# A change to a kernel

A Trainium2 kernel in raw Bass. Each change is traced through the code before it is run; then its result is given, and at the end why.

## The inputs

The reference program's inputs, by name, type and shape:

~~~text
x: float32 [3125, 128]
src: int32 [53125]
dst: int32 [53125]
edge_attr_128: float32 [53125, 128]
edge_weight: float32 [53125]
L0_gnn_weight: float32 [128, 128]
L1_gnn_u: float32 [1, 16]
L1_gnn_W1: float32 [272, 128]
L1_gnn_b1: float32 [128]
L1_gnn_g1: float32 [128]
L1_gnn_be1: float32 [128]
L1_gnn_W2: float32 [128, 128]
L1_gnn_b2: float32 [128]
L1_gnn_g2: float32 [128]
L1_gnn_be2: float32 [128]
L1_gnn_W3: float32 [128, 128]
L1_gnn_b3: float32 [128]
~~~

## The kernel

This version passes the check below. Parts that the changes do not touch are left out, as marked.

~~~python
from contextlib import ExitStack
import concourse.bass as bass
from concourse import mybir
F32 = mybir.dt.float32
I32 = mybir.dt.int32
F16 = mybir.dt.float16
ALU = mybir.AluOpType
ACT = mybir.ActivationFunctionType
AX = mybir.AxisListType
P = 128
N_NODES = 3125
N_EDGES = 53125
D = 128
D_U = 16
W = 125
TILES = N_NODES // W
J = 18
WIN = P * J
COLS = TILES * J
ROW = N_EDGES // W
SAMPLE = 25
NS = ROW // SAMPLE
B = TILES + 1
SLOTS = TILES + 1
PARTS = 2
W_SCALE = 4096.0
FIELDS = 2 + PARTS
GROUP = 4
BATCHES = -(-SLOTS // GROUP)
RING = 4
PAIR = 2
FIRST = 5
ON_ACT = 12
STAGES = 4
ROUND = 12582912.0
EPS = 1e-5
FJ = ROW // TILES
assert TILES * W == N_NODES and W * ROW == N_EDGES and FJ * TILES == ROW and NS * SAMPLE == ROW
def wait_count(engine, semaphore, count):
    if isinstance(count, int) and count <= 0:
        return
    engine.wait_ge(semaphore, count)
ARENA = RING * J * D + PAIR * (P * J // 2 + FIELDS * B * J // 2 + J * W) + ON_ACT * W
def gnn(nc, x, src, dst, edge_attr, edge_weight, w0, u, w1, b1, g1, be1, w2, b2, g2, be2, w3, b3, out):
    with ExitStack() as ctx:
        def sb(name, shape, dt=F32):
            return ctx.enter_context(nc.sbuf_tensor(name, shape, dt))
        def bank(name):
            return ctx.enter_context(nc.psum_tensor(name, [P, 512], F32))
        def sem(name):
            return ctx.enter_context(nc.semaphore(name))
# ... lines 52 to 60 left out
        before = sb("before", [P, P], F16)
        ident, ident16 = sb("ident", [P, P]), sb("ident16", [P, P], F16)
        dst_all = sb("dst_all", [W, ROW], I32)
        win_dst = sb("win_dst", [P, TILES, J], I32)
        win_src = sb("win_src", [P, TILES, J], I32)
        win_w = sb("win_w", [P, TILES, J])
        x_sb = sb("x_sb", [W, TILES, D])
        w0_sb, w1x_sb, w1a_sb, w2_sb, w3_sb = (sb(n, [D, D]) for n in ("w0_sb", "w1x_sb", "w1a_sb", "w2_sb", "w3_sb"))
        w1u_sb = sb("w1u_sb", [D_U + 1, D])
        u_col = sb("u_col", [D_U, 1])
        u_rep = sb("u_rep", [D_U + 1, W])
        b2_sb, b3_sb = sb("b2_sb", [1, D]), sb("b3_sb", [1, D])
        g1_sb, be1_sb, g2_sb, be2_sb = (sb(n, [D, 1]) for n in ("g1_sb", "be1_sb", "g2_sb", "be2_sb"))
# ... lines 74 to 82 left out
        dst_lo1 = sb("dst_lo1", [P, TILES, J])
# ... lines 84 to 90 left out
        def carve(parts, shape, dt=F32):
# ... lines 92 to 102 left out
            return flat
        attr = [carve(P, [J * D]) for _ in range(RING)]
        at_rank = [carve(P, [P, J], F16) for _ in range(PAIR)]
        values = [carve(P, [FIELDS, B * J], F16) for _ in range(PAIR)]
        at_node = [carve(P, [J, W]) for _ in range(PAIR)]
        distance = carve(P, [ON_ACT, W])
        assert (TILES - 1) % RING == 0
        taken[0] = J * D
        tgt1h, weighted = [None, None], [None, None]
        tgt1h[0], src1h = carve(P, [W, SLOTS], F16), carve(P, [W, SLOTS], F16)
        weighted[0] = [carve(P, [W, SLOTS], F16) for _ in range(PARTS)]
        assert taken[0] <= RING * J * D
        taken[0] = RING * J * D
        tgt1h[1] = carve(P, [W, SLOTS], F16)
        weighted[1] = [carve(P, [W, SLOTS], F16) for _ in range(PARTS)]
# ... lines 118 to 125 left out
        in_set = [sb(f"in_set{i}", [P, B, J], F16) for i in range(PAIR)]
        count = [sb(f"count{i}", [P, B, J], F16) for i in range(PAIR)]
        own_count = sb("own_count", [P, B, J], F16)
        records = sb("records", [P, TILES + 1, FIELDS, SLOTS], F16)
        agg1 = sb("agg1", [D, TILES, W])
        extra0 = sb("extra0", [P, TILES, D])
        x1_kept = extra0[0:W]
        lo1_now = [sb(f"lo1_now{i}", [P, J]) for i in range(PAIR)]
        cover = sb("cover", [P, 2])
        covered = sb("covered", [P, 2])
        flag_f = sb("flag_f", [1, 2])
        flag = sb("flag", [1, 1], I32)
        x_own = [sb(f"x_own{i}", [W, D]) for i in range(PAIR)]
        agg1_own = sb("agg1_own", [D, W])
        agg0_t = sb("agg0_t", [D, W])
        to_norm = sb("to_norm", [W, STAGES, D])
        normed = sb("normed", [W, STAGES - 1, D])
        turned = sb("turned", [D, STAGES - 1, W])
        result = [sb(f"result{i}", [W, D]) for i in range(PAIR)]
# ... lines 145 to 153 left out
        gen1_ps, gen0_ps = banks[4], banks[5]
        names = """iota ones before ident zeroed eps dst_in sampled below below_n start_sum start_f start bucket_end node_no
            x_in weights_in u_rep setup in_set count base own_count rank at_rank values at_node lo1_now distance at_node_act
            rec_mm agg1_mm records agg1 cover cover_sum flag_f flag
            tgt1h src1h weighted adj_mm adj agg_mm agg0 x_own agg1_own
            layer_mm relu sums stats mean_var std rstd normed turn_mm turned kept
            gen_turn gen_zeroed gen_in gen_x gen_dve gen_at gen_mm gen_step gen_done""".split()
        s = {n: sem(f"s_{n}") for n in names}
        s_out = [sem(f"s_out{i}") for i in range(PAIR)]
        s_window_in = [sem(f"s_window_in{i}") for i in range(2)]
        s_window_w_in = [sem(f"s_window_w_in{i}") for i in range(2)]
        s_attr_in = [sem(f"s_attr_in{i}") for i in range(RING)]
        x_by_tile = x.rearrange("(t w) f -> w t f", w=W)
        out_by_tile = out.rearrange("(t w) f -> t w f", w=W)
        n_weights = 14
        n_setup = 24
        def window(flat, at):
            return flat[bass.ds(at, WIN)].rearrange("(p j) -> p j", j=J)
        def cols(t, g):
            return t[:, bass.ds(g, 1), :].rearrange("p a j -> p (a j)")
        ORDER = [[0, 1, 2, 0, 1, 2, 0], [1, 2, 0, 1, 2, 0, 1]]
        def used_before(p, q):
            line = ORDER[p] + ORDER[1 - p] + ORDER[p][:q]
            return next(k for k in range(1, 2 * BATCHES) if line[-k] == ORDER[p][q])
        def slots_of(q):
            return range(q * GROUP, min((q + 1) * GROUP, SLOTS))
        def edge_windows(engine, step):
            for g in range(FIRST):
                step(g, g % RING)
            with engine.Fori(0, (TILES - FIRST) // RING) as turn:
                for k in range(FIRST, FIRST + RING):
                    step(turn * RING + k, k % RING)
        def tile_steps(engine, step):
            def at(b, p, low):
                step(b, p, low < TILES, max(0, low - TILES), min(low, STAGES))
            for b in range(STAGES):
                at(b, b % 2, b)
            with engine.Fori(STAGES // 2, TILES // 2) as pair:
                for p in range(2):
                    step(pair * 2 + p, p, True, 0, STAGES)
            for b in range(TILES - 1, TILES + STAGES):
                at(b, b % 2, b)
        def load_columns(engine, to, of, part, landed):
            low, high = ((0, FIRST), (FIRST, TILES))[part]
            with engine.Fori(low, high) as g:
                at = engine.value_load(start[0:1, bass.ds(g, 1)], min_val=0, max_val=N_EDGES - WIN)
                engine.dma_start(cols(to, g), window(of, at)).then_inc(landed[part], 16)
        block = ctx.enter_context(nc.Block())
        @block.gpsimd
        def _(pool):
            nc.gpsimd.iota(bucket_no[:], pattern=[[1, B], [0, J]], base=1, channel_multiplier=0,
                           allow_small_or_imprecise_dtypes=True).then_inc(s["iota"], 1)
            nc.gpsimd.iota(threshold[:], pattern=[[W, TILES]], base=0, channel_multiplier=0,
                           allow_small_or_imprecise_dtypes=True).then_inc(s["iota"], 1)
            nc.gpsimd.memset(ones[:], 1.0).then_inc(s["ones"], 1)
            nc.gpsimd.iota(window_no[:], pattern=[[1, TILES], [0, J]], base=0, channel_multiplier=0,
                           allow_small_or_imprecise_dtypes=True).then_inc(s["iota"], 1)
            nc.gpsimd.memset(second_half[:, :, 0:J // 2], 0.0).then_inc(s["iota"], 1)
            nc.gpsimd.iota(second_half[:, :, J // 2:J], pattern=[[-1, TILES], [0, J - J // 2]], base=TILES,
                           channel_multiplier=0, allow_small_or_imprecise_dtypes=True).then_inc(s["iota"], 1)
            nc.gpsimd.memset(scan_mask[:, :, 1:J], 1.0).then_inc(s["iota"], 1)
            nc.gpsimd.memset(scan_mask[:, :, 0:1], 0.0).then_inc(s["iota"], 1)
            nc.gpsimd.memset(before[:], 1.0).then_inc(s["before"], 1)
            pool.wait_ge(s["before"], 1)
            nc.gpsimd.affine_select(out=before[:], in_=before[:], compare_op=ALU.is_ge, fill=0.0, base=-1,
                                    pattern=[[1, P]], channel_multiplier=-1).then_inc(s["before"], 1)
            nc.gpsimd.memset(ident16[:], 0.0).then_inc(s["ident"], 1)
            pool.wait_ge(s["ident"], 1)
            nc.gpsimd.affine_select(out=ident16[:], in_=ident16[:], compare_op=ALU.not_equal, fill=1.0, base=0,
                                    pattern=[[-1, P]], channel_multiplier=1).then_inc(s["ident"], 1)
            pool.wait_ge(s["start"], 1)
            load_columns(pool, win_w, edge_weight, 0, s_window_w_in)
            nc.gpsimd.iota(rank_no[:], pattern=[[1, P], [0, J]], base=1, channel_multiplier=0,
                           allow_small_or_imprecise_dtypes=True).then_inc(s["iota"], 1)
            nc.gpsimd.iota(node_no_f[:], pattern=[[1, W]], base=1, channel_multiplier=0,
                           allow_small_or_imprecise_dtypes=True).then_inc(s["iota"], 1)
            load_columns(pool, win_w, edge_weight, 1, s_window_w_in)
            nc.gpsimd.iota(node_no[:], pattern=[[1, W], [0, SLOTS]], base=0, channel_multiplier=0,
                           allow_small_or_imprecise_dtypes=True).then_inc(s["node_no"], 1)
            nc.gpsimd.memset(ident[:], 0.0).then_inc(s["ident"], 1)
            pool.wait_ge(s["ident"], 3)
            nc.gpsimd.affine_select(out=ident[:], in_=ident[:], compare_op=ALU.not_equal, fill=1.0, base=0,
                                    pattern=[[-1, P]], channel_multiplier=1).then_inc(s["ident"], 1)
            nc.gpsimd.memset(extra0[:], 0.0).then_inc(s["zeroed"], 1)
            nc.gpsimd.memset(records[:, TILES, :, :], 0.0).then_inc(s["zeroed"], 1)
            nc.gpsimd.memset(eps[:], EPS).then_inc(s["eps"], 1)
            pool.wait_ge(s["flag"], 1)
            general = pool.value_load(flag[0:1, 0:1], min_val=0, max_val=P + 1)
            with pool.If(general > 0):
                with pool.Fori(0, TILES) as q:
                    pool.wait_ge(s["gen_in"], 64 * (q + 1))
                    pool.sem_inc(s["gen_turn"], 1)
                    for j in range(FJ):
                        nc.gpsimd.indirect_dma_start(
                            out=gen_x[:, j, :], out_offset=None, in_=x[:, :],
                            in_offset=bass.IndirectOffsetOnAxis(ap=gen_dst[:, j:j + 1], axis=0),
                        ).then_inc(s["gen_x"], 16)
                    pool.wait_ge(s["gen_step"], TILES * (q + 1))
        @block.sync
        def _(sp):
            sp.dma_start(dst_all[:], dst.rearrange("(p c) -> p c", c=ROW)).then_inc(s["dst_in"], 16)
            sp.wait_ge(s["start"], 1)
            def load_features(g, k):
                at = sp.value_load(start[0:1, bass.ds(g, 1)], min_val=0, max_val=N_EDGES - WIN)
                wait_count(sp, s["agg1_mm"], g - RING + 1)
                sp.dma_start(attr[k], edge_attr[bass.ds(at, WIN), :].rearrange("(p j) f -> p (j f)", j=J)) \
                  .then_inc(s_attr_in[k], 16)
            load_columns(sp, win_src, src, 0, s_window_in)
            for k in range(RING):
                load_features(k, k)
            load_columns(sp, win_src, src, 1, s_window_in)
            with sp.Fori(1, TILES // RING) as turn:
                for k in range(RING):
                    load_features(turn * RING + k, k)
            load_features(TILES - 1, 0)
            sp.wait_ge(s["flag"], 1)
            general = sp.value_load(flag[0:1, 0:1], min_val=0, max_val=P + 1)
            with sp.If(general > 0):
                with sp.Fori(0, TILES) as q:
                    for to, of in ((gen_src, src), (gen_dst, dst), (gen_w, edge_weight)):
                        sp.dma_start(to, of.rearrange("(p c) -> p c", c=ROW)[:, bass.ds(q * FJ, FJ)]) \
                          .then_inc(s["gen_in"], 16)
                    sp.dma_start(gen_attr, edge_attr.rearrange("(p c) f -> p c f", c=ROW)[:, bass.ds(q * FJ, FJ), :]) \
                      .then_inc(s["gen_in"], 16)
                    sp.wait_ge(s["gen_step"], TILES * (q + 1))
                    sp.sem_inc(s["gen_turn"], 1)
            def store(b, p, new, lo, hi):
                if hi == STAGES:
                    sp.wait_ge(s["normed"], b)
                    sp.dma_start(out_by_tile[bass.ds(b - STAGES, 1), :, :].rearrange("a w f -> (a w) f"),
                                 result[p][:]).then_inc(s_out[p], 16)
            tile_steps(sp, store)
            sp.wait_ge(s_out[0], 16 * (TILES - TILES // 2))
            sp.wait_ge(s_out[1], 16 * (TILES // 2))
        @block.scalar
        def _(act):
            act.wait_ge(s["start"], 1)
            load_columns(act, win_dst, dst, 0, s_window_in)
            load_columns(act, win_dst, dst, 1, s_window_in)
            act.dma_start(x_sb[:], x_by_tile).then_inc(s["x_in"], 16)
            for to, of in ((w0_sb[:], w0), (w1x_sb[:], w1[0:D, :]), (w1a_sb[:], w1[D:2 * D, :]), (w2_sb[:], w2),
                           (w3_sb[:], w3), (w1u_sb[0:D_U, :], w1[2 * D:2 * D + D_U, :]),
                           (w1u_sb[D_U:D_U + 1, :], b1.rearrange("(a n) -> a n", a=1)),
                           (u_col[:], u.rearrange("a n -> n a")),
                           (b2_sb[:], b2.rearrange("(a n) -> a n", a=1)), (b3_sb[:], b3.rearrange("(a n) -> a n", a=1)),
                           (g1_sb[:], g1.rearrange("(n a) -> n a", a=1)), (be1_sb[:], be1.rearrange("(n a) -> n a", a=1)),
                           (g2_sb[:], g2.rearrange("(n a) -> n a", a=1)), (be2_sb[:], be2.rearrange("(n a) -> n a", a=1))):
                act.dma_start(to, of).then_inc(s["weights_in"], 16)
            act.wait_ge(s["iota"], 9)
            act.wait_ge(s["ones"], 1)
            def keep(g, k):
                p = k % PAIR
                if isinstance(g, int) and g == 0:
                    act.wait_ge(s["setup"], n_setup)
                if isinstance(g, int) and g == FIRST - 1:
                    act.wait_ge(s["setup"], 2 * n_setup)
                wait_count(act, s["distance"], g - PAIR + 1)
                nc.scalar.activation(lo1_now[p][:], cols(dst_lo1, g), ACT.Copy).then_inc(s["lo1_now"], 1)
                act.wait_ge(s["lo1_now"], g + 1)
                wait_count(act, s["at_node_act"], g)
                for j in range(ON_ACT):
                    i = nc.scalar.activation(distance[:, j, :], node_no_f[:], ACT.Abs, scale=-1.0,
                                             bias=lo1_now[p][:, j:j + 1])
                i.then_inc(s["distance"], 1)
                act.wait_ge(s["distance"], g + 1)
                wait_count(act, s["agg1_mm"], g - PAIR + 1)
                nc.scalar.activation(at_node[p][:, 0:ON_ACT, :], distance[:], ACT.Relu, scale=-1.0,
                                     bias=ones[:, 0:1]).then_inc(s["at_node_act"], 1)
                if not (isinstance(g, int) and g == 0):
                    keep_sums(g - 1, 1 - p)
            def keep_sums(g, p):
                act.wait_ge(s["rec_mm"], g + 1)
                by_field = rec_ps[p][:, 0:FIELDS * B].rearrange("p (f b) -> p f b", b=B)
                nc.scalar.activation(
                    records[:, 0:TILES, :, bass.ds(g, 1)].rearrange("p t f a -> p f (t a)"),
                    by_field[:, :, 0:TILES], ACT.Copy).then_inc(s["records"], 1)
                nc.scalar.activation(
                    records[:, bass.ds(g, 1), :, TILES:SLOTS].rearrange("p a f c -> p (a f) c"),
                    by_field[:, :, TILES:B], ACT.Copy).then_inc(s["records"], 1)
                act.wait_ge(s["agg1_mm"], g + 1)
                nc.scalar.activation(cols(agg1, g), agg1_ps[p][:, 0:W], ACT.Copy).then_inc(s["agg1"], 1)
            edge_windows(act, keep)
            keep_sums(TILES - 1, (TILES - 1) % PAIR)
            act.wait_ge(s["flag"], 1)
            general = act.value_load(flag[0:1, 0:1], min_val=0, max_val=P + 1)
            with act.If(general > 0):
                act.wait_ge(s["gen_done"], 1)
            act.wait_ge(s["x_in"], 16)
            act.wait_ge(s["weights_in"], 16 * n_weights)
            act.wait_ge(s["eps"], 1)
            def tile(b, p, new, lo, hi):
                def keep_adj(q):
                    if not new:
                        return
                    k = ORDER[p][q]
                    n = len(slots_of(q)) * W
                    act.wait_ge(s["adj_mm"], BATCHES * b + q + 1)
                    if not isinstance(b, int) or BATCHES * b + q >= used_before(p, q):
                        act.wait_ge(s["agg_mm"], BATCHES * b + q - used_before(p, q) + 1)
                    nc.scalar.activation(adj[k][:, 0:n], adj_ps[k][0:W, 0:n], ACT.Copy).then_inc(s["adj"], 1)
                keep_adj(0)
                if new:
                    wait_count(act, s["agg_mm"], BATCHES * (b - 1))
                    nc.scalar.activation(x_own[p][:], x_sb[:, bass.ds(b, 1), :].rearrange("p a f -> p (a f)"),
                                         ACT.Copy).then_inc(s["x_own"], 1)
                if lo <= 1 < hi:
                    wait_count(act, s["layer_mm"], b - 1)
                    nc.scalar.activation(agg1_own[:], cols(agg1, b - 2), ACT.Copy).then_inc(s["agg1_own"], 1)
                keep_adj(1)
                if hi > 1:
# ... lines 364 to 379 left out
                if low < high:
                    act.wait_ge(s["layer_mm"], b)
                    wait_count(act, s["normed"], b - 1)
                    nc.scalar.activation(to_norm[:, low:high, :], hidden_ps[:, low - 1:high - 1, :], ACT.Relu).then_inc(s["relu"], 1)
                keep_adj(3)
                keep_adj(4)
# ... lines 386 to 392 left out
            tile_steps(act, tile)
        @block.vector
        def _(dve):
            dve.wait_ge(s["dst_in"], 16)
            nc.vector.tensor_copy(sampled[:], dst_all[:].rearrange("p (n s) -> p n s", s=SAMPLE)[:, :, 0]) \
              .then_inc(s["sampled"], 1)
            dve.wait_ge(s["sampled"], 1)
            dve.wait_ge(s["iota"], 2)
            nc.vector.tensor_tensor(below[:], sampled[:].unsqueeze(1).to_broadcast([W, TILES, NS]),
                                    threshold[:].unsqueeze(2).to_broadcast([W, TILES, NS]), ALU.is_lt) \
              .then_inc(s["below"], 1)
            dve.wait_ge(s["below"], 1)
            nc.vector.tensor_reduce(below_n[:], below[:], AX.X, ALU.add).then_inc(s["below_n"], 1)
            dve.wait_ge(s["start_sum"], 1)
            nc.vector.tensor_scalar(start_f[:], start_ps[0:1, 0:TILES], float(SAMPLE), -float(SAMPLE), ALU.mult, ALU.add) \
              .then_inc(s["start_f"], 1)
            dve.wait_ge(s["start_f"], 1)
            nc.vector.tensor_scalar(start[:], start_f[:], 0.0, float(N_EDGES - WIN), ALU.max, ALU.min) \
              .then_inc(s["start"], 1)
            TT, TS, STT = nc.vector.tensor_tensor, nc.vector.tensor_scalar, nc.vector.scalar_tensor_tensor
            def prepare(part, low, high):
                c, fc = slice(low, high), slice(low * J, high * J)
                flat = "p t j -> p (t j)"
                f = [field[:, k, fc].rearrange("p (t j) -> p t j", j=J) for k in range(FIELDS)]
                n = [n_setup * part]
                def done(instruction):
                    n[0] += 1
                    instruction.then_inc(s["setup"], 1)
                def ready():
                    dve.wait_ge(s["setup"], n[0])
                dve.wait_ge(s_window_in[part], 16 * 2 * (high - low))
                done(nc.vector.tensor_copy(dst_f[:, c], win_dst[:, c]))
                done(nc.vector.tensor_copy(src_f[:, c], win_src[:, c]))
                dve.wait_ge(s_window_w_in[part], 16 * (high - low))
                done(TS(w_scaled[:, c], win_w[:, c], W_SCALE, None, ALU.mult))
                ready()
                done(TS(dst_t[:, c], dst_f[:, c], -(W - 1) / 2, 1.0 / W, ALU.add, ALU.mult))
                done(TS(src_t[:, c], src_f[:, c], -(W - 1) / 2, 1.0 / W, ALU.add, ALU.mult))
                done(nc.vector.tensor_copy(f[2], w_scaled[:, c]))
                ready()
                done(TS(dst_t[:, c], dst_t[:, c], ROUND, -ROUND, ALU.add, ALU.add))
                done(TS(src_t[:, c], src_t[:, c], ROUND, -ROUND, ALU.add, ALU.add))
                done(TT(w_rest[:, c], w_scaled[:, c], f[2], ALU.subtract))
                ready()
                done(STT(dst_lo[:, c], dst_t[:, c], -float(W), dst_f[:, c], ALU.mult, ALU.add))
                done(STT(src_lo[:, c], src_t[:, c], -float(W), src_f[:, c], ALU.mult, ALU.add))
                done(TT(valid[:, c], dst_t[:, c], window_no[:, c], ALU.is_equal))
                done(TT(own_tile[:, c], src_t[:, c], window_no[:, c], ALU.is_equal))
                done(nc.vector.tensor_copy(f[3], w_rest[:, c]))
                ready()
                done(nc.vector.tensor_copy(f[0], src_lo[:, c]))
                done(nc.vector.tensor_copy(f[1], dst_lo[:, c]))
                done(STT(dst_lo1[:, c], dst_lo[:, c], 1.0, valid[:, c], ALU.add, ALU.mult))
                done(TT(shift[:, c], own_tile[:, c], second_half[:, c], ALU.mult))
                done(TT(exact[:, c], f[2], f[3], ALU.add))
                ready()
                done(TT(bucket_f[:, c], src_t[:, c], shift[:, c], ALU.add))
                done(TT(exact[:, c], exact[:, c], w_scaled[:, c], ALU.is_equal))
                ready()
                done(TT(exact[:, c], exact[:, c], valid[:, c], ALU.mult))
                ready()
                done(STT(bucket[:, c], bucket_f[:, c], 1.0, valid[:, c], ALU.add, ALU.mult))
                done(nc.vector.tensor_reduce(covered[:, part:part + 1], exact[:, c], AX.XY, ALU.add))
                ready()
                assert n[0] == n_setup * (part + 1)
            nc.vector.memset(bucket[:, TILES, :], 0.0).then_inc(s["bucket_end"], 1)
            dve.wait_ge(s["iota"], 5)
            prepare(0, 0, FIRST)
            def set_one_hot(g, p):
                wait_count(dve, s["values"], g - PAIR + 1)
                wait_count(dve, s["count"], g - PAIR + 1)
                TT(in_set[p][:], cols(bucket, g).unsqueeze(1).to_broadcast([P, B, J]), bucket_no[:], ALU.is_equal) \
                    .then_inc(s["in_set"], 1)
            def set_count(g, p):
                dve.wait_ge(s["in_set"], g + 1)
                wait_count(dve, s["base"], g - PAIR + 1)
                nc.vector.tensor_tensor_scan(
                    count[p][:].rearrange("p b j -> p (b j)"), scan_mask[:].rearrange("p b j -> p (b j)"),
                    in_set[p][:].rearrange("p b j -> p (b j)"), 0.0, ALU.mult, ALU.add).then_inc(s["count"], 1)
            dve.wait_ge(s["iota"], 9)
            dve.wait_ge(s["bucket_end"], 1)
            set_one_hot(0, 0)
            set_count(0, 0)
            def window_step(g, k):
                p = k % PAIR
                dve.wait_ge(s["base"], g + 1)
                wait_count(dve, s["rank"], g)
                TT(own_count[:], base_ps[p][:, 0:B * J].rearrange("p (b j) -> p b j", j=J), in_set[p][:], ALU.mult) \
                    .then_inc(s["own_count"], 1)
                if isinstance(g, int) and g == FIRST - 1:
                    prepare(1, FIRST, TILES)
                set_one_hot(g + 1, 1 - p)
                dve.wait_ge(s["own_count"], g + 1)
                rank = rank_all[:, bass.ds(g * J, J)]
                nc.vector.tensor_reduce(rank, own_count[:].rearrange("p b j -> p j b"), AX.X, ALU.max) \
                    .then_inc(s["rank"], 1)
                wait_count(dve, s["rec_mm"], g - PAIR + 1)
                TT(values[p].rearrange("p f (b j) -> p f b j", j=J),
                   in_set[p][:].unsqueeze(1).to_broadcast([P, FIELDS, B, J]),
                   field[:, :, bass.ds(g * J, J)].unsqueeze(2).to_broadcast([P, FIELDS, B, J]), ALU.mult) \
                    .then_inc(s["values"], 1)
                set_count(g + 1, 1 - p)
                dve.wait_ge(s["rank"], g + 1)
                TT(at_rank[p], rank.unsqueeze(1).to_broadcast([P, P, J]), rank_no[:], ALU.is_equal) \
                    .then_inc(s["at_rank"], 1)
                wait_count(dve, s["agg1_mm"], g - PAIR + 1)
                TT(at_node[p][:, ON_ACT:J, :], node_no_f[:].unsqueeze(1).to_broadcast([P, J - ON_ACT, W]),
                   cols(dst_lo1, g)[:, ON_ACT:J].unsqueeze(2).to_broadcast([P, J - ON_ACT, W]), ALU.is_equal) \
                    .then_inc(s["at_node"], 1)
            edge_windows(dve, window_step)
            def from_records(b, k):
                one = records[:, bass.ds(b, 1), k, :].rearrange("p a c -> p (a c)")
                return one.unsqueeze(1).to_broadcast([P, W, SLOTS])
            def target_one_hot(b, p):
                wait_count(dve, s["adj_mm"], BATCHES * (b - 1))
                TT(tgt1h[p], from_records(b, 1), node_no[:], ALU.is_equal).then_inc(s["tgt1h"], 1)
            def source_one_hot(b):
                wait_count(dve, s["weighted"], PARTS * b)
                TT(src1h, from_records(b, 0), node_no[:], ALU.is_equal).then_inc(s["src1h"], 1)
            def weigh(b, p, k):
                dve.wait_ge(s["src1h"], b + 1)
                wait_count(dve, s["adj_mm"], BATCHES * (b - 1))
                TT(weighted[p][k], src1h, from_records(b, 2 + k), ALU.mult).then_inc(s["weighted"], 1)
            dve.wait_ge(s["weights_in"], 16 * n_weights)
            nc.vector.memset(u_rep[:], 1.0).then_inc(s["u_rep"], 1)
            TT(cover[:, 0:1], covered[:, 0:1], covered[:, 1:2], ALU.add).then_inc(s["cover"], 1)
            dve.wait_ge(s["rank"], TILES)
            nc.vector.tensor_reduce(cover[:, 1:2], rank_all[:], AX.X, ALU.max).then_inc(s["cover"], 1)
            dve.wait_ge(s["u_rep"], 1)
            nc.vector.tensor_copy(u_rep[0:D_U, :], u_col[:].to_broadcast([D_U, W])).then_inc(s["u_rep"], 1)
            dve.wait_ge(s["cover"], 2)
            TS(cover[:, 1:2], cover[:, 1:2], float(P), None, ALU.is_gt).then_inc(s["cover"], 1)
            dve.wait_ge(s["records"], 2 * TILES)
            dve.wait_ge(s["agg1_mm"], TILES - 1)
            dve.wait_ge(s["node_no"], 1)
# ... lines 528 to 539 left out
            dve.wait_ge(s["weighted"], PARTS)
            TT(flag[:], flag_f[:, 0:1], flag_ps[0:1, 1:2], ALU.add).then_inc(s["flag"], 1)
            dve.wait_ge(s["flag"], 1)
            general = dve.value_load(flag[0:1, 0:1], min_val=0, max_val=P + 1)
            PREP, STEP = 3, 6
            with dve.If(general > 0):
                nc.vector.memset(records[:], 0.0).then_inc(s["gen_zeroed"], 1)
                nc.vector.memset(agg1[:], 0.0).then_inc(s["gen_zeroed"], 1)
                dve.wait_ge(s["gen_zeroed"], 2)
                with dve.Fori(0, TILES) as q:
                    at = q * (PREP + STEP * TILES)
                    dve.wait_ge(s["gen_in"], 64 * (q + 1))
                    dve.wait_ge(s["gen_x"], 16 * FJ * (q + 1))
                    TS(gen_dst_f, gen_dst, 1.0, None, ALU.add).then_inc(s["gen_dve"], 1)
                    TS(gen_src_f, gen_src, 1.0, None, ALU.add).then_inc(s["gen_dve"], 1)
                    TT(gen_x, gen_x, gen_w.unsqueeze(2).to_broadcast([W, FJ, D]), ALU.mult).then_inc(s["gen_dve"], 1)
                    with dve.Fori(0, TILES) as t:
                        dve.wait_ge(s["gen_dve"], at + PREP + STEP * t)
                        nodes = node_no_f[0:W, :].unsqueeze(1).to_broadcast([W, FJ, W])
                        TT(gen_at_dst, nodes, gen_dst_f.unsqueeze(2).to_broadcast([W, FJ, W]), ALU.is_equal) \
                            .then_inc(s["gen_dve"], 1)
                        TT(gen_at_src, nodes, gen_src_f.unsqueeze(2).to_broadcast([W, FJ, W]), ALU.is_equal) \
                            .then_inc(s["gen_dve"], 1)
                        dve.wait_ge(s["gen_dve"], at + PREP + STEP * t + 2)
                        TS(gen_dst_f, gen_dst_f, -float(W), None, ALU.add).then_inc(s["gen_dve"], 1)
                        TS(gen_src_f, gen_src_f, -float(W), None, ALU.add).then_inc(s["gen_dve"], 1)
                        dve.wait_ge(s["gen_mm"], q * TILES + t + 1)
                        TT(cols(agg1, t), cols(agg1, t), gen1_ps[:, 0:W], ALU.add).then_inc(s["gen_dve"], 1)
                        TT(cols(extra0, t)[:, 0:W], cols(extra0, t)[:, 0:W], gen0_ps[:, 0:W], ALU.add).then_inc(s["gen_dve"], 1)
                        dve.wait_ge(s["gen_dve"], at + PREP + STEP * t + STEP)
                        dve.sem_inc(s["gen_step"], 1)
                TT(tgt1h[0], from_records(0, 1), node_no[:], ALU.is_equal).then_inc(s["gen_zeroed"], 1)
                for k in range(PARTS):
                    nc.vector.memset(weighted[0][k], 0.0).then_inc(s["gen_zeroed"], 1)
                dve.wait_ge(s["gen_zeroed"], 3 + PARTS)
                dve.sem_inc(s["gen_done"], 1)
            dve.wait_ge(s["x_in"], 16)
            target_one_hot(1, 1)
            def tile(b, p, new, lo, hi):
# ... lines 579 to 587 left out
                if hi > lo:
# ... lines 589 to 597 left out
                    if lo == 0 or hi == STAGES:
                        i.then_inc(s["sums"], 1)
                        dve.wait_ge(s["sums"], b if lo == 0 else b)
                    for k in [k for k in (0, 3, 1, 2) if lo <= k < hi]:
                        if k == max(lo, 1) and k < 3:
# ... lines 603 to 615 left out
                if hi > lo:
                    dve.wait_ge(s["std"], b)
                    nc.vector.reciprocal(rstd[:, lo:hi], std[:, lo:hi]).then_inc(s["rstd"], 1)
                    dve.wait_ge(s["rstd"], b)
                    if hi > 1:
# ... lines 621 to 631 left out
        def _(pe):
            MM = nc.tensor.matmul
# ... lines 634 to 638 left out
            def count_ranks(g, p):
                pe.wait_ge(s["count"], g + 1)
                wait_count(pe, s["own_count"], g - PAIR + 1)
                to = base_ps[p][:, 0:B * J].rearrange("p (b j) -> p b j", j=J)
                MM(to, before[:], count[p][:, :, J - 1:J].to_broadcast([P, B, J]), start=True, stop=False)
                MM(to, ident16[:], count[p][:], start=False, stop=True).then_inc(s["base"], 1)
            count_ranks(0, 0)
            def window_step(g, k):
# ... lines 647 to 656 left out
                pe.wait_ge(s["at_node_act"], g + 1)
                pe.wait_ge(s_attr_in[k], 16 * (g // RING + 1) if isinstance(g, int) else 16 + 4 * (g - k))
                wait_count(pe, s["agg1"], g - PAIR + 1)
                for j in range(J):
# ... lines 661 to 663 left out
            edge_windows(pe, window_step)
            pe.wait_ge(s["cover"], 3)
            MM(flag_ps[:, 0:2], ones[:], cover[:], start=True, stop=True).then_inc(s["cover_sum"], 1)
            pe.wait_ge(s["flag"], 1)
            general = pe.value_load(flag[0:1, 0:1], min_val=0, max_val=P + 1)
            with pe.If(general > 0):
# ... lines 670 to 676 left out
                pe.wait_ge(s["gen_done"], 1)
            pe.wait_ge(s["x_in"], 16)
            pe.wait_ge(s["weights_in"], 16 * n_weights)
            pe.wait_ge(s["u_rep"], 2)
            pe.wait_ge(s["ident"], 4)
            def tile(b, p, new, lo, hi):
                def blocks(q):
                    k = ORDER[p][q]
                    if q == 0:
                        pe.wait_ge(s["tgt1h"], b + 1)
                        pe.wait_ge(s["weighted"], PARTS * (b + 1))
                    if not isinstance(b, int) or BATCHES * b + q >= used_before(p, q):
                        pe.wait_ge(s["adj"], BATCHES * b + q - used_before(p, q) + 1)
                    for c, slot in enumerate(slots_of(q)):
                        for part in range(PARTS):
                            i = MM(adj_ps[k][0:W, c * W:(c + 1) * W], tgt1h[p][:, :, slot],
                                   weighted[p][part][:, :, slot], start=(part == 0), stop=(part == PARTS - 1))
                    i.then_inc(s["adj_mm"], 1)
                def aggregate(t, p, q):
                    pe.wait_ge(s["adj"], BATCHES * t + q + 1)
                    if q == 0:
                        wait_count(pe, s["agg0"], t - 1)
                        pe.wait_ge(s["x_own"], t + 1)
                    for c, slot in enumerate(slots_of(q)):
                        rows = x_sb[:, slot, :] if slot < TILES else x_own[p][:]
                        i = MM(agg0_ps[p][:, 0:W], rows, adj[ORDER[p][q]][:, c * W:(c + 1) * W],
                               start=(slot == 0), stop=(slot == SLOTS - 1))
                    i.then_inc(s["agg_mm"], 1)
# ... lines 705 to 740 left out
_INS = ["x", "src", "dst", "edge_attr_128", "edge_weight", "L0_gnn_weight", "L1_gnn_u", "L1_gnn_W1", "L1_gnn_b1",
        "L1_gnn_g1", "L1_gnn_be1", "L1_gnn_W2", "L1_gnn_b2", "L1_gnn_g2", "L1_gnn_be2", "L1_gnn_W3", "L1_gnn_b3"]
def kernel(**inputs):
# ... lines 744 to 748 left out
    for name in _INS:
        a = np.ascontiguousarray(inputs[name])
        arrays[f"in_{name}"] = a
        args.append(nc.dram_tensor(f"in_{name}", a.shape, mybir.dt.from_np(a.dtype), kind="ExternalInput").ap())
    args.append(nc.dram_tensor("out_0", (N_NODES, D), F32, kind="ExternalOutput").ap())
# ... lines 754 to 756 left out
~~~

## The check

Each version is built for the chip and then run in the instruction-level simulator with its race detector on. The run must end, and the outputs must be finite and agree with the reference within bounds. A version can fail by a data race, a semaphore race, a deadlock, NaN or inf, wrong values, a read of memory that it has not written, or a refusal by the build. The simulator fills memory that was never written with NaN and refuses most reads of bytes that still belong to an earlier tile.

## Change 1, to the kernel above

~~~diff
--- before.py
+++ after.py
@@ -29,8 +29,9 @@
 BATCHES = -(-SLOTS // GROUP)
 RING = 4
 PAIR = 2
-FIRST = 5
-ON_ACT = 12
+PART_ENDS = [3, 9, 25]
+FIRST = PART_ENDS[1]
+ON_ACT = 11
 STAGES = 4
 ROUND = 12582912.0
 EPS = 1e-5
@@ -132,7 +133,7 @@
         x1_kept = extra0[0:W]
         lo1_now = [sb(f"lo1_now{i}", [P, J]) for i in range(PAIR)]
         cover = sb("cover", [P, 2])
-        covered = sb("covered", [P, 2])
+        covered = sb("covered", [P, len(PART_ENDS)])
         flag_f = sb("flag_f", [1, 2])
         flag = sb("flag", [1, 1], I32)
         x_own = [sb(f"x_own{i}", [W, D]) for i in range(PAIR)]
@@ -160,8 +161,8 @@
             gen_turn gen_zeroed gen_in gen_x gen_dve gen_at gen_mm gen_step gen_done""".split()
         s = {n: sem(f"s_{n}") for n in names}
         s_out = [sem(f"s_out{i}") for i in range(PAIR)]
-        s_window_in = [sem(f"s_window_in{i}") for i in range(2)]
-        s_window_w_in = [sem(f"s_window_w_in{i}") for i in range(2)]
+        s_window_in = [sem(f"s_window_in{i}") for i in range(len(PART_ENDS))]
+        s_window_in_pool = [sem(f"s_window_in_pool{i}") for i in range(len(PART_ENDS))]
         s_attr_in = [sem(f"s_attr_in{i}") for i in range(RING)]
         x_by_tile = x.rearrange("(t w) f -> w t f", w=W)
         out_by_tile = out.rearrange("(t w) f -> t w f", w=W)
@@ -193,11 +194,12 @@
                     step(pair * 2 + p, p, True, 0, STAGES)
             for b in range(TILES - 1, TILES + STAGES):
                 at(b, b % 2, b)
-        def load_columns(engine, to, of, part, landed):
-            low, high = ((0, FIRST), (FIRST, TILES))[part]
+        def part_of(part):
+            return ([0] + PART_ENDS)[part], PART_ENDS[part]
+        def load_columns(engine, to, of, low, high, landed):
             with engine.Fori(low, high) as g:
                 at = engine.value_load(start[0:1, bass.ds(g, 1)], min_val=0, max_val=N_EDGES - WIN)
-                engine.dma_start(cols(to, g), window(of, at)).then_inc(landed[part], 16)
+                engine.dma_start(cols(to, g), window(of, at)).then_inc(landed, 16)
         block = ctx.enter_context(nc.Block())
         @block.gpsimd
         def _(pool):
@@ -222,12 +224,14 @@
             nc.gpsimd.affine_select(out=ident16[:], in_=ident16[:], compare_op=ALU.not_equal, fill=1.0, base=0,
                                     pattern=[[-1, P]], channel_multiplier=1).then_inc(s["ident"], 1)
             pool.wait_ge(s["start"], 1)
-            load_columns(pool, win_w, edge_weight, 0, s_window_w_in)
+            load_columns(pool, win_w, edge_weight, *part_of(0), s_window_in_pool[0])
             nc.gpsimd.iota(rank_no[:], pattern=[[1, P], [0, J]], base=1, channel_multiplier=0,
                            allow_small_or_imprecise_dtypes=True).then_inc(s["iota"], 1)
             nc.gpsimd.iota(node_no_f[:], pattern=[[1, W]], base=1, channel_multiplier=0,
                            allow_small_or_imprecise_dtypes=True).then_inc(s["iota"], 1)
-            load_columns(pool, win_w, edge_weight, 1, s_window_w_in)
+            load_columns(pool, win_w, edge_weight, *part_of(1), s_window_in_pool[1])
+            for to, of in ((win_w, edge_weight), (win_dst, dst)):
+                load_columns(pool, to, of, *part_of(2), s_window_in_pool[2])
             nc.gpsimd.iota(node_no[:], pattern=[[1, W], [0, SLOTS]], base=0, channel_multiplier=0,
                            allow_small_or_imprecise_dtypes=True).then_inc(s["node_no"], 1)
             nc.gpsimd.memset(ident[:], 0.0).then_inc(s["ident"], 1)
@@ -258,11 +262,26 @@
                 wait_count(sp, s["agg1_mm"], g - RING + 1)
                 sp.dma_start(attr[k], edge_attr[bass.ds(at, WIN), :].rearrange("(p j) f -> p (j f)", j=J)) \
                   .then_inc(s_attr_in[k], 16)
-            load_columns(sp, win_src, src, 0, s_window_in)
+            load_columns(sp, win_src, src, *part_of(0), s_window_in[0])
             for k in range(RING):
                 load_features(k, k)
-            load_columns(sp, win_src, src, 1, s_window_in)
-            with sp.Fori(1, TILES // RING) as turn:
+            for to, of in ((win_src, src), (win_dst, dst)):
+                load_columns(sp, to, of, *part_of(1), s_window_in[1])
+            low, high = part_of(2)
+            for k in range(RING):
+                load_features(RING + k, k)
+                load_columns(sp, win_src, src, low + (high - low) // RING * k, low + (high - low) // RING * (k + 1),
+                             s_window_in[2])
+            sp.dma_start(x_sb[:], x_by_tile).then_inc(s["x_in"], 16)
+            for to, of in ((w0_sb[:], w0), (w1x_sb[:], w1[0:D, :]), (w1a_sb[:], w1[D:2 * D, :]), (w2_sb[:], w2),
+                           (w3_sb[:], w3), (w1u_sb[0:D_U, :], w1[2 * D:2 * D + D_U, :]),
+                           (w1u_sb[D_U:D_U + 1, :], b1.rearrange("(a n) -> a n", a=1)),
+                           (u_col[:], u.rearrange("a n -> n a")),
+                           (b2_sb[:], b2.rearrange("(a n) -> a n", a=1)), (b3_sb[:], b3.rearrange("(a n) -> a n", a=1)),
+                           (g1_sb[:], g1.rearrange("(n a) -> n a", a=1)), (be1_sb[:], be1.rearrange("(n a) -> n a", a=1)),
+                           (g2_sb[:], g2.rearrange("(n a) -> n a", a=1)), (be2_sb[:], be2.rearrange("(n a) -> n a", a=1))):
+                sp.dma_start(to, of).then_inc(s["weights_in"], 16)
+            with sp.Fori(2, TILES // RING) as turn:
                 for k in range(RING):
                     load_features(turn * RING + k, k)
             load_features(TILES - 1, 0)
@@ -288,25 +307,13 @@
         @block.scalar
         def _(act):
             act.wait_ge(s["start"], 1)
-            load_columns(act, win_dst, dst, 0, s_window_in)
-            load_columns(act, win_dst, dst, 1, s_window_in)
-            act.dma_start(x_sb[:], x_by_tile).then_inc(s["x_in"], 16)
-            for to, of in ((w0_sb[:], w0), (w1x_sb[:], w1[0:D, :]), (w1a_sb[:], w1[D:2 * D, :]), (w2_sb[:], w2),
-                           (w3_sb[:], w3), (w1u_sb[0:D_U, :], w1[2 * D:2 * D + D_U, :]),
-                           (w1u_sb[D_U:D_U + 1, :], b1.rearrange("(a n) -> a n", a=1)),
-                           (u_col[:], u.rearrange("a n -> n a")),
-                           (b2_sb[:], b2.rearrange("(a n) -> a n", a=1)), (b3_sb[:], b3.rearrange("(a n) -> a n", a=1)),
-                           (g1_sb[:], g1.rearrange("(n a) -> n a", a=1)), (be1_sb[:], be1.rearrange("(n a) -> n a", a=1)),
-                           (g2_sb[:], g2.rearrange("(n a) -> n a", a=1)), (be2_sb[:], be2.rearrange("(n a) -> n a", a=1))):
-                act.dma_start(to, of).then_inc(s["weights_in"], 16)
+            load_columns(act, win_dst, dst, *part_of(0), s_window_in[0])
             act.wait_ge(s["iota"], 9)
             act.wait_ge(s["ones"], 1)
             def keep(g, k):
                 p = k % PAIR
-                if isinstance(g, int) and g == 0:
-                    act.wait_ge(s["setup"], n_setup)
-                if isinstance(g, int) and g == FIRST - 1:
-                    act.wait_ge(s["setup"], 2 * n_setup)
+                if isinstance(g, int) and g in [0] + PART_ENDS:
+                    act.wait_ge(s["setup"], n_setup * (([0] + PART_ENDS).index(g) + 1))
                 wait_count(act, s["distance"], g - PAIR + 1)
                 nc.scalar.activation(lo1_now[p][:], cols(dst_lo1, g), ACT.Copy).then_inc(s["lo1_now"], 1)
                 act.wait_ge(s["lo1_now"], g + 1)
@@ -410,7 +417,8 @@
             nc.vector.tensor_scalar(start[:], start_f[:], 0.0, float(N_EDGES - WIN), ALU.max, ALU.min) \
               .then_inc(s["start"], 1)
             TT, TS, STT = nc.vector.tensor_tensor, nc.vector.tensor_scalar, nc.vector.scalar_tensor_tensor
-            def prepare(part, low, high):
+            def prepare(part):
+                low, high = part_of(part)
                 c, fc = slice(low, high), slice(low * J, high * J)
                 flat = "p t j -> p (t j)"
                 f = [field[:, k, fc].rearrange("p (t j) -> p t j", j=J) for k in range(FIELDS)]
@@ -420,10 +428,11 @@
                     instruction.then_inc(s["setup"], 1)
                 def ready():
                     dve.wait_ge(s["setup"], n[0])
-                dve.wait_ge(s_window_in[part], 16 * 2 * (high - low))
+                n_pool = 2 if part == 2 else 1
+                dve.wait_ge(s_window_in[part], 16 * (3 - n_pool) * (high - low))
+                dve.wait_ge(s_window_in_pool[part], 16 * n_pool * (high - low))
                 done(nc.vector.tensor_copy(dst_f[:, c], win_dst[:, c]))
                 done(nc.vector.tensor_copy(src_f[:, c], win_src[:, c]))
-                dve.wait_ge(s_window_w_in[part], 16 * (high - low))
                 done(TS(w_scaled[:, c], win_w[:, c], W_SCALE, None, ALU.mult))
                 ready()
                 done(TS(dst_t[:, c], dst_f[:, c], -(W - 1) / 2, 1.0 / W, ALU.add, ALU.mult))
@@ -457,7 +466,7 @@
                 assert n[0] == n_setup * (part + 1)
             nc.vector.memset(bucket[:, TILES, :], 0.0).then_inc(s["bucket_end"], 1)
             dve.wait_ge(s["iota"], 5)
-            prepare(0, 0, FIRST)
+            prepare(0)
             def set_one_hot(g, p):
                 wait_count(dve, s["values"], g - PAIR + 1)
                 wait_count(dve, s["count"], g - PAIR + 1)
@@ -479,8 +488,8 @@
                 wait_count(dve, s["rank"], g)
                 TT(own_count[:], base_ps[p][:, 0:B * J].rearrange("p (b j) -> p b j", j=J), in_set[p][:], ALU.mult) \
                     .then_inc(s["own_count"], 1)
-                if isinstance(g, int) and g == FIRST - 1:
-                    prepare(1, FIRST, TILES)
+                if isinstance(g, int) and g + 1 in PART_ENDS:
+                    prepare(PART_ENDS.index(g + 1) + 1)
                 set_one_hot(g + 1, 1 - p)
                 dve.wait_ge(s["own_count"], g + 1)
                 rank = rank_all[:, bass.ds(g * J, J)]
@@ -515,7 +524,7 @@
                 TT(weighted[p][k], src1h, from_records(b, 2 + k), ALU.mult).then_inc(s["weighted"], 1)
             dve.wait_ge(s["weights_in"], 16 * n_weights)
             nc.vector.memset(u_rep[:], 1.0).then_inc(s["u_rep"], 1)
-            TT(cover[:, 0:1], covered[:, 0:1], covered[:, 1:2], ALU.add).then_inc(s["cover"], 1)
+            nc.vector.tensor_reduce(cover[:, 0:1], covered[:], AX.X, ALU.add).then_inc(s["cover"], 1)
             dve.wait_ge(s["rank"], TILES)
             nc.vector.tensor_reduce(cover[:, 1:2], rank_all[:], AX.X, ALU.max).then_inc(s["cover"], 1)
             dve.wait_ge(s["u_rep"], 1)
~~~

### Trace

1. Hunks in order.
- `PART_ENDS = [3, 9, 25]`, `FIRST = PART_ENDS[1]` (5 to 9), `ON_ACT` 12 to 11: window parts, static trips, `distance`, the split of `at_node`, `ARENA`.
- `covered` becomes [P, 3].
- `s_window_in` has three entries; `s_window_w_in` becomes `s_window_in_pool`, three entries.
- `part_of` is added; `load_columns` takes `low, high, landed`.
- Pool loads `win_w` for all parts and `win_dst` for part 2.
- SP loads `win_src` for all parts, `win_dst` for part 1, and `x_sb` and the weights; features 4 to 7 leave the loop, which starts at turn 2.
- ACT keeps only `win_dst` part 0; `keep` has a new `setup` wait.
- `prepare` uses `part_of` and new waits; its calls move to g = 2 and g = 8.
- `cover[:, 0:1]` comes from a `tensor_reduce` over `covered`.

2. Loop split. `edge_windows` runs g = 0..8 as Python integers, then `Fori(0, (25 - 9) // 4)` gives 4 turns with k = 9..12, so g = 9..24. Slots are k % 4 = 1, 2, 3, 0, and window 9 belongs in slot 1. The PE attribute wait in the loop at g = 9, k = 1 is 16 + 4*8 = 48, and 16*(9//4+1) = 48. At g = 24, k = 0 it is 16 + 96 = 112, the seventh load of slot 0 (0, 4, ..., 24). The counts agree.

3. Feature loads on SP. Windows 0..3, then 4..7 through `load_features(RING + k, k)`, then turns 2..5 give 8..23, then 24 in slot 0. Each slot keeps its order. Window 4 waits `agg1_mm` >= 1, window 7 waits 4, window 8 waits 5. No window is missing or doubled.

4. Column loads and counts. Part 0 is columns 0..2: SP's `src` and ACT's `dst` give 6 * 16 = 96 on `s_window_in[0]`; `prepare(0)` waits 16*2*3 = 96, and Pool's 48 is matched by 48.
Part 1 is columns 3..8: SP gives 12 * 16 = 192, waited as 16*2*6 = 192; Pool 96 against 96.
Part 2 is columns 9..24: SP's `src` pieces are 9..12, 13..16, 17..20, 21..24, giving 256 against 16*1*16 = 256; Pool gives 32 * 16 = 512 against 16*2*16 = 512. Each wait needs the whole total, so no partial arrival of two transfers meets it. The Trainium skill's DMA page says only the full increment means that all data landed, and these waits require that.

5. Can SP and DVE lock each other? The last `src` piece of part 2 follows `load_features(7)`, which waits `agg1_mm` >= 4. That needs windows 0..3 finished, and window 3 needs `prepare(1)`, whose `win_src` and `win_dst` loads SP issued before any of those feature waits. `prepare(2)` is called only in `window_step(8)`. No cycle closes.

6. Moved `x_sb` and weight loads. They come after `load_features(7)` and increment `x_in` by 16 and `weights_in` 14 times by 16. ACT, DVE and PE still wait on 16 and 16 * 14 before their tile phases; SP's next wait, `agg1_mm` >= 5, depends on none of them. Closed.

7. DVE calls of `prepare`. `g + 1 in PART_ENDS` holds at g = 2 (index 0, so `prepare(1)`) and at g = 8 (index 1, so `prepare(2)`), both integers. g + 1 = 25 appears only in the dynamic loop, where the `isinstance` test blocks it. On DVE, `set_one_hot(9)` follows `prepare(2)` and its final `ready()`, which waits `setup` >= 72. The DVE side is ordered, and `n[0] == n_setup * (part + 1)` holds from the starts 0, 24, 48.

8. ACT's wait for the same work. The old text waited at `g == FIRST - 1`, an integer trip, for both parts. The new text is `if isinstance(g, int) and g in [0] + PART_ENDS`. At g = 0 it waits 24, at g = 3 it waits 48. Index 2 is g = 9, which would wait 72. By step 2, window 9 is the first trip of the `Fori`, where g is `turn * RING + k`, a loop expression. By the same reading that keeps DVE's test out of the loop, no wait for 72 is emitted on ACT.

9. Does something else order it? In `keep(9)` ACT first waits `distance` >= 8, its own count, then runs `nc.scalar.activation(lo1_now[p][:], cols(dst_lo1, g), ACT.Copy)`, reading `dst_lo1` column 9. Before it, `keep(8)` ended with `keep_sums(7)`, waiting `rec_mm` >= 8 and `agg1_mm` >= 8. Those depend on DVE's `values`, `at_rank` and `at_node` of window 7.
Column 9 is written by `done(STT(dst_lo1[:, c], ...))` inside `prepare(2)`, in DVE's `window_step(8)`, after all of window 7. Nothing ACT has awaited depends on that instruction. The wait on `rec_mm` >= 9 is in `keep_sums(8)`, called at the end of `keep(9)`, after the read. So write and read are unordered.

10. Reach of the race. From `keep(10)` on, ACT has passed `rec_mm` >= 9; that follows `values(8)`, which DVE issues after `prepare(2)`'s last `ready()`. Only column 9 is exposed. If ACT arrives early, it reads bytes that no printed line wrote before, so NaN may enter `lo1_now`, `distance` and `at_node`. The architecture page of the Trainium skill says the engines run in parallel and synchronise only by semaphores, so time alone does not close this.

11. Remaining places. `distance` and the ACT part of `at_node` are 11 wide, DVE fills 11:18, and together they cover J = 18. `ARENA` shrinks with `distance` by 125 words; carve's later users are partly left out, but the visible `gen_*` shapes (about 17 * 506 = 8602 words) are far below 19267. The new reduce reads the three columns of `covered`, each written by one `prepare` and closed by `ready()`. At `keep(3)`, waiting 48 cannot lock, since DVE's `window_step(2)` reaches `prepare(1)` without needing `keep(3)`.

12. Weighing. Counts, loads and slots hold. One fault stands: ACT's read of `dst_lo1` column 9 has no ordering with DVE's write, on every schedule, because the third `setup` wait is tied to an integer g that only occurs in the dynamic loop. A read of unwritten bytes is possible as a consequence, depending on timing; the missing order is certain. The forecast is a data race on `dst_lo1`.

Verdict before the run: it fails with a data race (chance of passing: 4 in 100).

### Result

The version read memory that it had not written, or went out of bounds.

~~~text
RuntimeError: Attempt to read data for sbuf tensor dst_lo1 (id: 49) accessed memory that's uninitialized
~~~

## Why change 1 failed

Another version passed the same check. Against the failing version:

~~~diff
--- before.py
+++ after.py
@@ -312,8 +312,6 @@
             act.wait_ge(s["ones"], 1)
             def keep(g, k):
                 p = k % PAIR
-                if isinstance(g, int) and g in [0] + PART_ENDS:
-                    act.wait_ge(s["setup"], n_setup * (([0] + PART_ENDS).index(g) + 1))
                 wait_count(act, s["distance"], g - PAIR + 1)
                 nc.scalar.activation(lo1_now[p][:], cols(dst_lo1, g), ACT.Copy).then_inc(s["lo1_now"], 1)
                 act.wait_ge(s["lo1_now"], g + 1)
@@ -328,6 +326,8 @@
                                      bias=ones[:, 0:1]).then_inc(s["at_node_act"], 1)
                 if not (isinstance(g, int) and g == 0):
                     keep_sums(g - 1, 1 - p)
+                if isinstance(g, int) and g + 1 in PART_ENDS:
+                    act.wait_ge(s["setup"], n_setup * (PART_ENDS.index(g + 1) + 2))
             def keep_sums(g, p):
                 act.wait_ge(s["rec_mm"], g + 1)
                 by_field = rec_ps[p][:, 0:FIELDS * B].rearrange("p (f b) -> p f b", b=B)
@@ -339,6 +339,7 @@
                     by_field[:, :, TILES:B], ACT.Copy).then_inc(s["records"], 1)
                 act.wait_ge(s["agg1_mm"], g + 1)
                 nc.scalar.activation(cols(agg1, g), agg1_ps[p][:, 0:W], ACT.Copy).then_inc(s["agg1"], 1)
+            act.wait_ge(s["setup"], n_setup)
             edge_windows(act, keep)
             keep_sums(TILES - 1, (TILES - 1) % PAIR)
             act.wait_ge(s["flag"], 1)
~~~

The message names `dst_lo1`. In the failing version ACT's `keep` waits for `setup` only under `if isinstance(g, int) and g in [0] + PART_ENDS`. The integer trips are 0 to 8 (`FIRST = PART_ENDS[1]`, 9), so waits of 24 (g = 0) and 48 (g = 3) are emitted. The wait of 72, due at g = 9, never is, because window 9 is the first `Fori` trip.

ACT then runs `activation(lo1_now[p][:], cols(dst_lo1, g), ACT.Copy)` on column 9. Its earlier waits in `keep(8)` reach only `rec_mm` and `agg1_mm` of window 7. `prepare(2)`, which writes columns 9 to 24, sits in DVE's `window_step(8)`. Likely ACT read column 9 before the STT into `dst_lo1[:, c]`; the message prints no column.

The repair puts `if isinstance(g, int) and g + 1 in PART_ENDS:` at the end of `keep`, so g = 2 waits 48 and g = 8 waits 72, plus `act.wait_ge(s["setup"], n_setup)` before `edge_windows`. The wait of 72 at g = 8 is a real cure. The old kernel was protected by its wait at `g == FIRST - 1`, an integer trip.

A chip would be exposed too (not run): the Trainium skill's overview says engines synchronise only through semaphores, so column 9 could be stale.

The trace in hindsight. Steps 8 to 10 found the missing wait; step 12 misnamed the first symptom. It said "A read of unwritten bytes is possible as a consequence, depending on timing; the missing order is certain" and ranked the race first. It assumed, without checking, that the checker reports a missing order before it reports what the read meets. Step 10 already had the needed facts: no printed line wrote column 9 before `prepare(2)`, and DVE's `window_step(8)` must pass 24 setup instructions behind `s_window_in[2]` and `s_window_in_pool[2]`, 16 columns each of three arrays. ACT's next read needs only window 7. With memory never written being refused, an early read stops there; that pointed to a refused read of unwritten memory.

Step 10's "NaN may enter `lo1_now`" was also off: the read itself was refused. The counts in steps 2 to 7 recount correctly (48, 112, 96, 192, 256, 512). The trace named no second fault.

To carry over. When a guard such as `isinstance(g, int) and g in ...` moves with the static-trip bound, list the integer trips for each engine and check that every listed value at which the guarded step is needed is one of them. If an unguarded engine read of SBUF such as this `activation` runs before the producer that first writes those bytes, expect the unwritten read to be reported.
